# A change to a kernel

A Trainium2 kernel in raw Bass. Each change is traced through the code before it is run; then its result is given, and at the end why.

## The inputs

From the reference program:

~~~python
kernel_name = 'mk_seq_preln_d1_jaxref_r4_48b1ac'
~~~

The reference program's inputs, by name, type and shape:

~~~text
L0_attn_q_x: float32 [16, 512, 256]
L0_attn_ln1_w: float32 [256]
L0_attn_ln1_b: float32 [256]
L0_attn_wq: float32 [256, 256]
L0_attn_bq: float32 [256]
L0_attn_wk: float32 [256, 256]
L0_attn_bk: float32 [256]
L0_attn_wv: float32 [256, 256]
L0_attn_bv: float32 [256]
L0_attn_wo: float32 [256, 256]
L0_attn_bo: float32 [256]
L0_attn_ln2_w: float32 [256]
L0_attn_ln2_b: float32 [256]
L0_attn_fc_w: float32 [256, 1024]
L0_attn_fc_b: float32 [1024]
L0_attn_proj_w: float32 [1024, 256]
L0_attn_proj_b: float32 [256]
L0_ffn_gate_w: float32 [8, 256]
L0_ffn_w_up: float32 [8, 768, 256]
L0_ffn_w_down: float32 [8, 256, 384]
L0_ffn_sg_gate: float32 [384, 256]
L0_ffn_sg_up: float32 [384, 256]
L0_ffn_sg_down: float32 [256, 384]
~~~

## The kernel

This version passes the check below. Parts that the changes do not touch are left out, as marked.

~~~python
from contextlib import ExitStack
import concourse.bass as bass
from concourse import mybir
FP32 = mybir.dt.float32
BF16 = mybir.dt.bfloat16
INT32 = mybir.dt.int32
UINT32 = mybir.dt.uint32
ALU = mybir.AluOpType
ACT = mybir.ActivationFunctionType
AX = mybir.AxisListType
P = 128
TOKENS = 16 * 512
D = 256
KC = D // P
HEADS = 16
HD = D // HEADS
MLP = 4 * D
FCH = MLP // P
EXPERTS = 8
HALF = 384
HCH = HALF // P
TPB = 4
BLOCK = TPB * P
BLOCKS = TOKENS // BLOCK
EPS = 1e-5
REGION = TOKENS + P
SORTED_TILES = 2 * TOKENS // P + EXPERTS - 1
SPARE_TILES = EXPERTS
ROW = D + 4
C_TOK, C_W0, C_W1, C_E0 = D, D + 1, D + 2, D + 3
EXW = KC * 2 * HALF + HCH * D
POOL_TILE = 3
DVE_HEADS = 12
POOL_HEADS = HEADS - DVE_HEADS
ORDER = (POOL_TILE, 0, 1, 2)
POOL_STEPS, DVE_STEPS = 22, 76
HE = HD + 1
def build(nc, x, wqkv, b_tok, ln1w, ln1b, ln2w, ln2b, wo, fc_w, fc_b, proj_w, gate_w, sg_up, sg_down,
          experts, out):
    ctx = ExitStack()
    with ctx:
        def sb(name, shape, dt=FP32):
            return ctx.enter_context(nc.sbuf_tensor(name, shape, dt))
        def sem(name):
            return ctx.enter_context(nc.semaphore(name))
        x_blk = x.rearrange("(b t p) d -> b p t d", t=TPB, p=P)
        out_blk = out[0:TOKENS, :].rearrange("(b t p) d -> b p t d", t=TPB, p=P)
        rows_sorted = nc.dram_tensor("rows_sorted", [EXPERTS * REGION + SPARE_TILES * P, ROW], FP32,
# ... lines 49 to 70 left out
        prod = sb("prod", [P, HEADS * HE * HD])
# ... lines 72 to 82 left out
        rows = sb("rows", [P, TPB, ROW])
# ... lines 84 to 92 left out
        neg_1 = sb("neg_1", [P, 1])
        act_tmp = sb("act_tmp", [P, 4])
        top_v = sb("top_v", [P, TPB, 8])
        top_i = sb("top_i", [P, TPB, 8], UINT32)
        iota_e = sb("iota_e", [P, EXPERTS])
        iota_r = sb("iota_r", [P, EXPERTS])
        first2 = sb("first2", [P, 2, TPB])
        gap = sb("gap", [P, TPB])
        gap_e = sb("gap_e", [P, TPB])
        onehot = sb("onehot", [P, 2, TPB, EXPERTS])
        chosen = sb("chosen", [P, TPB, EXPERTS], BF16)
        free_row = sb("free_row", [P, EXPERTS])
        rank = sb("rank", [P, TPB, EXPERTS])
        slot_w = sb("slot_w", [P, 2, TPB, EXPERTS])
        slot = sb("slot", [P, 2 * TPB], INT32)
        tok = sb("tok", [P, TPB])
        pad_row = sb("pad_row", [P, ROW])
        pad_at = sb("pad_at", [P, EXPERTS], INT32)
        iota_p = sb("iota_p", [P, 1])
        def carver(buffer):
            used = [0]
            def piece(n):
                used[0] += n
                assert used[0] <= buffer.shape[1]
                return buffer[:, used[0] - n:used[0]]
            return piece
        piece, piece_pool = carver(prod), carver(prod_pool)
# ... lines 120 to 124 left out
        tab_e = piece(SORTED_TILES)
# ... lines 126 to 131 left out
        tok_i = [piece(1).bitcast(INT32) for _ in range(2)]
        w_tmp = piece(2)
        meta = piece(ROW - D)
        yg = [piece_pool(D) for _ in range(2)]
        tab_first = piece_pool(SORTED_TILES)
        iota_k = piece_pool(SORTED_TILES)
        bias_hi = prod_pool[:, 0:5 * D // 2].bitcast(BF16)
        def bank(name):
            return ctx.enter_context(nc.psum_tensor(name, [P, 512], FP32))
        p_xT, p_q0, p_q1, p_v, p_b0, p_b1, p_b2, p_b3 = (
            bank(n) for n in ("p_xT", "p_q0", "p_q1", "p_v", "p_b0", "p_b1", "p_b2", "p_b3"))
        p_qk = (p_q0, p_q1)
        def small(j):
            used = [D]
            def piece(n):
                used[0] += n
                assert used[0] <= 2 * D
                return p_qk[j][:, used[0] - n:used[0]]
            return (piece(2 * TPB).rearrange("p (t s) -> p t s", s=2),
                    piece(2 * TPB).rearrange("p (t s) -> p t s", s=2),
                    piece(2 * HEADS).rearrange("p (i h) -> p i h", i=2))
        mv_a, mv_b, _ = small(1)
        den = [small(j)[2] for j in range(2)]
        shared_bank = (p_b0, p_b2, p_b3)
        LOGITS, RANKS = 0, 2 * TPB * EXPERTS
        gate_bank, up_bank, y_bank = (p_q0, p_b0), (p_q1, p_b1), (p_b2, p_b3)
        weights_in = [sem(f"weights_in{j}") for j in range(3)]
        experts_in = sem("experts_in")
        pool_const = sem("pool_const")
        const_ready = sem("const_ready")
# ... lines 162 to 170 left out
        xnT_ready = sem("xnT_ready")
        qkv_psum = sem("qkv_psum")
        qkv_taken = sem("qkv_taken")
        feat_ready = sem("feat_ready")
        pq_free = sem("pq_free")
# ... lines 176 to 203 left out
        gap_ready = sem("gap_ready")
        gap_exp = sem("gap_exp")
        chosen_ready = sem("chosen_ready")
        ranks_psum = sem("ranks_psum")
        ranks_read = sem("ranks_read")
        slots_ready = sem("slots_ready")
# ... lines 210 to 216 left out
        dve_done = sem("dve_done")
# ... lines 218 to 222 left out
        tables_ready = sem("tables_ready")
# ... lines 224 to 230 left out
        g_act = sem("g_act")
        hg_ready = sem("hg_ready")
        hgT_psum = sem("hgT_psum")
        hgT_ready = sem("hgT_ready")
        y_psum = sem("y_psum")
        y_ready = sem("y_ready")
        added = sem("added")
        def wait(eng, s, value):
            if not isinstance(value, int) or value > 0:
                eng.wait_ge(s, value)
        def stand_alone(eng):
            eng.sem_inc(waits_passed, 1)
        class Chain:
            def __init__(self, eng, s):
                self.eng, self.s, self.base, self.n = eng, s, 0, 0
            def __call__(self, ins):
                self.later(ins)
                self.sync()
            def later(self, ins):
                self.n += 1
                ins.then_inc(self.s, 1)
                return self.n
            def reached(self, n):
                self.eng.wait_ge(self.s, self.base + n)
            def sync(self):
                self.eng.wait_ge(self.s, self.base + self.n)
            def enter(self, done, per_round):
                self.before, self.per_round = self.base + self.n, per_round
                self.base, self.n = self.before + done * per_round, 0
            def leave(self, rounds):
                assert self.n == self.per_round, f"{self.n} steps in a round"
                self.base, self.n = self.before + rounds * self.per_round, 0
        def announce(eng, ins, s, value):
            ins.then_inc(s, 1)
            eng.wait_ge(s, value)
        FIRST, LAST = 3, BLOCKS
        block = ctx.enter_context(nc.Block())
        @block.sync
        def _(sp):
            sp.dma_start(xin[:], x_blk[0]).then_inc(xin_loaded, 16)
            for dst, src in ((wqkv_sb, wqkv), (ln_sb[:, 0, :], ln1w), (ln_sb[:, 1, :], ln1b),
                             (ln_sb[:, 2, :], ln2w), (ln_sb[:, 3, :], ln2b), (fcb_sb, fc_b)):
                sp.dma_start(dst[:] if dst in (wqkv_sb, fcb_sb) else dst, src).then_inc(weights_in[0], 16)
            sp.dma_start(prod[:, 0:5 * D], b_tok.to_broadcast([P, 5 * D])).then_inc(weights_in[0], 16)
            for dst, src in ((wo_sb, wo), (fc_sb, fc_w), (proj_sb, proj_w)):
                sp.dma_start(dst[:], src).then_inc(weights_in[1], 16)
            for dst, src in ((gate_sb, gate_w), (sgup_sb, sg_up), (sgdn_sb, sg_down)):
                sp.dma_start(dst[:], src).then_inc(weights_in[2], 16)
            sp.wait_ge(const_ready, 1)
            sp.dma_start(rows_sorted[EXPERTS * REGION:, :].rearrange("(j p) d -> p j d", p=P),
                         pad_row[:].unsqueeze(1).to_broadcast([P, SPARE_TILES, ROW])
                         ).then_inc(init_stored, 16)
            sp.dma_start(out[TOKENS:TOKENS + P, :], pad_row[:, 0:D]).then_inc(init_stored, 16)
            def body(c, core, stage_b, tail):
                if stage_b:
                    wait(sp, x1_read, c - 1)
                    sp.dma_start(xres[:], x_blk[bass.ds(c - 1, 1)].rearrange("b p t d -> p (b t) d")
                                 ).then_inc(xres_loaded, 16)
                if core and (not isinstance(c, int) or c < BLOCKS - 1):
                    wait(sp, xT_psum, 4 * (c + 1))
                    sp.dma_start(xin[:], x_blk[bass.ds(c + 1, 1)].rearrange("b p t d -> p (b t) d")
                                 ).then_inc(xin_loaded, 16)
                if isinstance(c, int) and c in (1, 2):
                    for e in range((c - 1) * EXPERTS // 2, c * EXPERTS // 2):
                        sp.dma_start(exp_sb[:, e, :], experts[e]).then_inc(experts_in, 16)
                if tail:
                    wait(sp, out_ready, c - 1)
                    sp.dma_start(out_blk[bass.ds(c - 2, 1)].rearrange("b p t d -> p (b t) d"), x1[:]
                                 ).then_inc(out_stored, 16)
            for c in range(FIRST):
                body(c, True, c >= 1, c >= 2)
            with sp.Fori(FIRST, LAST - 1) as c:
                body(c, True, True, True)
            body(BLOCKS - 1, True, True, True)
            body(BLOCKS, False, True, True)
            sp.wait_ge(pads_at, 1)
            for e in range(EXPERTS):
                row = sp.value_load(pad_at[0:1, e:e + 1], min_val=0, max_val=EXPERTS * REGION - P)
                sp.dma_start(rows_sorted[bass.ds(row, P), :], pad_row[:]).then_inc(pads_stored, 16)
            sp.wait_ge(tables_ready, 1)
            sp.wait_ge(init_stored, 32)
            sp.wait_ge(pads_stored, 16 * EXPERTS)
            sp.wait_ge(scattered, 16 * 2 * TPB * BLOCKS)
            def load(k, j):
                row = sp.value_load(tab_row[0:1, bass.ds(k, 1)], min_val=0,
                                    max_val=EXPERTS * REGION + (SPARE_TILES - 1) * P)
                wait(sp, gT_psum, k - 1)
                wait(sp, xg_meta, k - 1)
                sp.dma_start(xg[j], rows_sorted[bass.ds(row, P), :]).then_inc(xg_loaded[j], 16)
            load(0, 0)
            load(1, 1)
            body(BLOCKS + 1, False, False, True)
            with sp.Fori(1, SORTED_TILES // 2) as m:
                load(2 * m, 0)
                load(2 * m + 1, 1)
            load(SORTED_TILES - 1, 0)
            sp.wait_ge(out_stored, 16 * BLOCKS)
            sp.wait_ge(added, 16 * SORTED_TILES)
        @block.gpsimd
        def _(pool):
            g = nc.gpsimd
            done = Chain(pool, pool_done)
            done(g.memset(ident[:], 0.0))
            g.affine_select(out=ident[:], in_=ident[:], compare_op=ALU.not_equal, fill=1.0, base=0,
                            pattern=[[-1, P]], channel_multiplier=1).then_inc(pool_const, 1)
            done(g.memset(ones_bf[:], 1.0))
            g.affine_select(out=before_bf[:], in_=ones_bf[:], compare_op=ALU.is_gt, fill=0.0, base=0,
                            pattern=[[1, P]], channel_multiplier=-1).then_inc(pool_const, 1)
            done(g.memset(v_pool[:], 1.0))
            g.iota(iota_e[:], [[1, EXPERTS]], base=0, channel_multiplier=0,
                   allow_small_or_imprecise_dtypes=True).then_inc(pool_const, 1)
            g.iota(iota_r[:], [[REGION, EXPERTS]], base=0, channel_multiplier=0,
                   allow_small_or_imprecise_dtypes=True).then_inc(pool_const, 1)
            g.iota(tok[:], [[P, TPB]], base=-BLOCK, channel_multiplier=1,
                   allow_small_or_imprecise_dtypes=True).then_inc(pool_const, 1)
            g.iota(iota_p[:], [[0, 1]], base=0, channel_multiplier=1,
                   allow_small_or_imprecise_dtypes=True).then_inc(pool_const, 1)
            def halve_once(at, w, n):
                done(g.tensor_tensor(prod_pool[:, at:at + n * w], prod_pool[:, at:at + n * w],
                                     prod_pool[:, at + n * w:at + 2 * n * w], ALU.add))
            def halve(dst, at=0, first=8):
                w = dst.shape[-1]
                n = first
                while n > 1:
                    halve_once(at, w, n)
                    n //= 2
                return g.tensor_tensor(dst, prod_pool[:, at:at + w], prod_pool[:, at + w:at + 2 * w], ALU.add)
            def heads(c, u):
                wait(pool, share_ready, 3 * c + u)
                n = HD * POOL_HEADS * HE
                at = HEADS * HE * HD // 2
                done(g.tensor_tensor(
                    prod_pool[:, at:at + n].rearrange("p (d h e) -> p d h e", d=HD, e=HE),
                    fq_pool[u % 2][:].rearrange("p h d -> p d h").unsqueeze(3)
                    .to_broadcast([P, HD, POOL_HEADS, HE]),
                    kvT[u % 2][:].rearrange("p e d -> p d e").unsqueeze(2)
                    .to_broadcast([P, HD, POOL_HEADS, HE]), ALU.mult))
                announce(pool, halve(qkv[u % 2][:, DVE_HEADS:, :].rearrange("p h e -> p (h e)"), at),
                         share_done, 3 * c + u)
            def scatter(c):
                wait(pool, slots_ready, c - 1)
                stand_alone(pool)
                done.later(g.tensor_scalar(tok[:], tok[:], float(BLOCK), None, ALU.add))
                done(g.tensor_copy(rows[:, :, C_E0], first2[:, 0, :]))
                stand_alone(pool)
                done(g.tensor_copy(rows[:, :, C_TOK], tok[:]))
                stand_alone(pool)
                for s in range(2):
                    for t in range(TPB):
                        pool.indirect_dma_start(
                            out=rows_sorted[:, :],
                            out_offset=bass.IndirectOffsetOnAxis(
                                ap=slot[:, s * TPB + t:s * TPB + t + 1], axis=0),
                            in_=rows[:, t, :], in_offset=None).then_inc(scattered, 16)
            def gate_shared(c):
                wait(pool, up_taken, 2 * HCH * (c - 1))
                announce(pool, g.tensor_tensor(sg_g, sg_g, sg_u, ALU.mult), shared_h, c - 1)
            def body(c, core, stage_b, tail):
                if tail and (core or stage_b):
                    gate_shared(c)
                if core:
                    wait(pool, feat_ready, 4 * c + 1)
                    done(g.tensor_tensor(
                        prod_pool[:].rearrange("p (h d e) -> p h d e", h=HEADS, d=HD),
                        fqk_pool[:, D:2 * D].rearrange("p (d h) -> p h d", d=HD).unsqueeze(3)
                        .to_broadcast([P, HEADS, HD, HE]),
                        v_pool[:].unsqueeze(2).to_broadcast([P, HEADS, HD, HE]), ALU.mult))
                    halve_once(0, HD * HE, 8)
                    heads(c, 1)
                    announce(pool, halve(kv_pool[:].rearrange("p d e -> p (d e)"), first=4), pool_v_used, c + 1)
                if tail:
                    scatter(c)
                if stage_b:
                    wait(pool, xres_loaded, 16 * c)
                    wait(pool, ln2_var, c)
                    announce(pool, g.tensor_tensor(xres[:], xres[:], xmid[:], ALU.add), xsum_ready, c)
                if core:
                    heads(c, 2)
                    announce(pool, g.tensor_tensor(
                        prod_pool[:].rearrange("p (d h e) -> p d h e", d=HD, h=HEADS),
                        fqk_pool[:, 0:D].rearrange("p (h d) -> p d h", h=HEADS).unsqueeze(3)
                        .to_broadcast([P, HD, HEADS, HE]),
                        kv_pool[:].unsqueeze(2).to_broadcast([P, HD, HEADS, HE]), ALU.mult),
                        pool_q_used, c + 1)
                    announce(pool, halve(qkv_pool[:].rearrange("p h e -> p (h e)")), pool_qkv, c + 1)
                    heads(c, 3)
# ... lines 417 to 419 left out
                done.enter(c - FIRST, POOL_STEPS)
                body(c, True, True, True)
                done.leave(LAST - FIRST)
            body(BLOCKS, False, True, True)
            g.iota(iota_k, [[1, SORTED_TILES]], base=0, channel_multiplier=0,
                   allow_small_or_imprecise_dtypes=True).then_inc(pool_const, 1)
            body(BLOCKS + 1, False, False, True)
            pool.wait_ge(out_stored, 16 * BLOCKS)
            pool.wait_ge(init_stored, 32)
            def add(k, j):
                pool.wait_ge(y_ready, k + 1)
                wait(pool, added, 16 * k)
                stand_alone(pool)
                pool.indirect_dma_start(out=out[:, :],
                                        out_offset=bass.IndirectOffsetOnAxis(ap=tok_i[j], axis=0),
                                        in_=yg[j], in_offset=None, compute_op=ALU.add).then_inc(added, 16)
            add(0, 0)
            add(1, 1)
            with pool.Fori(1, SORTED_TILES // 2) as m:
                add(2 * m, 0)
                add(2 * m + 1, 1)
            add(SORTED_TILES - 1, 0)
        @block.scalar
        def _(act):
            a = nc.scalar
            def take_x(c, u):
                n = 4 * c + u
                wait(act, xT_psum, n + 1)
                wait(act, qkv_psum, n - 1)
                for k in range(KC):
                    ins = a.activation(xnT[u % 2][:, k, :], p_xT[:, k * P:(k + 1) * P], ACT.Identity,
                                       bias=ln_sb[:, 1, k:k + 1], scale=ln_sb[:, 0, k:k + 1])
                ins.then_inc(xnT_ready, 1)
            def take_qkv(c, u):
                n = 4 * c + u
                wait(act, qkv_psum, n + 1)
                wait(act, feat_ready, n - 1)
                a.activation(eqk[u % 2][:], p_qk[u % 2][:], ACT.Exp, bias=neg_1[:, 0:1])
                if u == 0:
                    wait(act, pool_v_used, c)
                    ins = a.activation(v_pool[:, :, 0:HD],
                                       p_v[:, 0:D].rearrange("p (e h) -> p h e", h=HEADS), ACT.Copy)
                else:
                    wait(act, pq_free, n - 1)
                    ins = a.activation(v_dve[u % 2][:].rearrange("p e h -> p (e h)"), p_v[:, 0:D], ACT.Copy)
                ins.then_inc(qkv_taken, 1)
            def norm(dst, src, scales, ready):
                for t in range(TPB):
                    a.activation(dst(t), src(t), ACT.Identity, bias=scales[:, 1, t:t + 1],
                                 scale=scales[:, 0, t:t + 1]).then_inc(ready, 1)
            def norm_1(b):
                wait(act, ln1_scale, b + 1)
                norm(lambda t: xin[:, t, :], lambda t: xin[:, t, :], rs_a[:, 1:4:2], xhat_ready)
            def take_pair(c, banks, psum, ready):
                for k, bnk in enumerate(banks):
                    wait(act, psum, KC * (c - 1) + k + 1)
                    a.activation(bT[:, k, :], bnk[:], ACT.Copy).then_inc(ready, 1)
            def take_shared(c, parts):
                for n in parts:
                    wait(act, up_psum, 2 * HCH * (c - 1) + n + 1)
                    dst, func = ((sg_g, ACT.Silu), (sg_u, ACT.Copy))[n % 2]
                    a.activation(dst[:, n // 2, :], shared_bank[n % 3][:], func).then_inc(up_taken, 1)
            def table(func, at=1):
                a.activation(act_tmp[:, at:at + 1], act_tmp[:, 0:1], func)
            def body(c, core, stage_b, tail):
# ... lines 485 to 536 left out
                    table(ACT.Silu)
                    take_shared(c, range(3))
                if more:
                    take_qkv(c + 1, 1)
                if stage_b:
                    wait(act, gap_ready, c)
                    a.activation(gap_e[:], gap[:], ACT.Exp).then_inc(gap_exp, 1)
                    table(ACT.Silu, 2)
                    take_shared(c, range(3, 2 * HCH))
            act.wait_ge(pool_const, 3)
            act.wait_ge(tmp_ready, 1)
            wait(act, ln1_var, 1)
            a.activation(sq_a[:], sq_a[:], ACT.Sqrt).then_inc(ln1_std, 1)
# ... lines 550 to 561 left out
            def take_gT(k, j):
                act.wait_ge(gT_psum, k + 1)
                wait(act, gu_psum, k - 1)
                a.activation(xgT[j], p_xT[:, 0:D], ACT.Copy).then_inc(gT_ready, 1)
            def silu(k, j):
                act.wait_ge(gate_psum, k + 1)
                wait(act, hg_ready, k)
                a.activation(hact, gate_bank[j][:, 0:HALF], ACT.Silu).then_inc(g_act, 1)
            def weigh(k, j):
                act.wait_ge(y_psum, k + 1)
                wait(act, w_ready, k + 1)
                wait(act, added, 16 * (k - 1))
                a.activation(yg[j], y_bank[j][:, 0:D], ACT.Copy, scale=w_row[j]).then_inc(y_ready, 1)
            act.wait_ge(tables_ready, 1)
            take_gT(0, 0)
            silu(0, 0)
            take_gT(1, 1)
            def pair(k, j):
                silu(k, j)
                take_gT(k + 1, 1 - j)
                weigh(k - 1, 1 - j)
# ... lines 583 to 592 left out
        def _(dve):
            v = nc.vector
            done = Chain(dve, dve_done)
            def stats(src, mv):
                for t in range(TPB):
                    done.later(v.bn_stats(st6[:, t, :], src(t)))
                averages(mv)
            def averages(mv):
                done.sync()
                stand_alone(dve)
                for t in range(TPB):
                    done.later(v.bn_aggr(mv[:, t, :], st6[:, t, :]))
                done.sync()
            def ln1_stats(b):
                wait(dve, xin_loaded, 16 * (b + 1))
                stats(lambda t: xin[:, t, :], mv_a)
                done.later(v.tensor_scalar(sq_a[:, 0, :], mv_a[:, :, 1], 1.0, EPS, ALU.mult, ALU.add))
                v.tensor_scalar(sq_a[:, 1, :], mv_a[:, :, 1], 1.0 + EPS, EPS * EPS,
                                              ALU.mult, ALU.add).then_inc(ln1_var, 1)
            def ln1_scales(b):
                wait(dve, ln1_std, b + 1)
                done(v.reciprocal(rs_a[:, 0:2], sq_a[:]))
                v.scalar_tensor_tensor(rs_a[:, 2:4], mv_a[:, :, 0].unsqueeze(1).to_broadcast([P, 2, TPB]), -1.0,
                                       rs_a[:, 0:2], ALU.mult, ALU.mult).then_inc(ln1_scale, 1)
            def scales_b(std, scale, c):
                wait(dve, std, c)
                done(v.reciprocal(rs_b[:, 0], sq_b[:]))
                v.scalar_tensor_tensor(rs_b[:, 1, :], mv_b[:, :, 0], -1.0, rs_b[:, 0, :],
                                                     ALU.mult, ALU.mult).then_inc(scale, 1)
            def keep_scales(c):
                wait(dve, a_ready, TPB * c)
                wait(dve, ln1_scale, c + 1)
                v.tensor_reduce(a_scale[:], rs_a[:, 0:4:2].unsqueeze(3), AX.X, ALU.add).then_inc(scale_ready, 1)
            def features(c, u):
                n = 4 * c + u
                wait(dve, qkv_taken, n + 1)
                out = fqk_pool if u == 0 else p_qk[u % 2]
                v.scalar_tensor_tensor(out[:], eqk[u % 2][:], 1.0, p_qk[u % 2][:], ALU.min, ALU.max
                                       ).then_inc(feat_ready, 1)
                if u > 0:
                    dve.wait_ge(feat_ready, n + 1)
                    done.later(v.tensor_copy(fq_pool[u % 2][:].rearrange("p h d -> p (h d)"),
                                             p_qk[u % 2][:, DVE_HEADS * HD:D]))
            def kv_products(u):
                fk = p_qk[u % 2][:, D:2 * D].rearrange("p (d h) -> p d h", d=HD)
                done.later(v.tensor_reduce(kvT[u % 2][:, HD, :], fk, AX.X, ALU.add))
                done.later(v.tensor_tensor(
                    prod[:, 0:HD * HD * HEADS].rearrange("p (e d h) -> p e d h", e=HD, d=HD),
                    fk.unsqueeze(1).to_broadcast([P, HD, HD, HEADS]),
                    v_dve[u % 2][:].unsqueeze(2).to_broadcast([P, HD, HD, HEADS]), ALU.mult))
            def kv_sum(u, half):
                e = HD // 2
                return v.tensor_reduce(
                    kvT[u % 2][:, half * e:(half + 1) * e, :].rearrange("p e d -> p (e d)"),
                    prod[:, half * e * HD * HEADS:(half + 1) * e * HD * HEADS]
                    .rearrange("p (a h) -> p a h", h=HEADS), AX.X, ALU.add)
            def kv_sums_1(u):
                done.sync()
                done.later(kv_sum(u, 0))
            def kv_sums_2(c, u):
                done.sync()
                announce(dve, kv_sum(u, 1), share_ready, 3 * c + u)
            def q_products(c, u, free):
                done.sync()
                n = DVE_HEADS
                ins = v.tensor_tensor(
                    prod[:, 0:n * HE * HD].rearrange("p (h e d) -> p h e d", h=n, e=HE),
                    p_qk[u % 2][:, 0:n * HD].rearrange("p (h d) -> p h d", h=n).unsqueeze(2)
                    .to_broadcast([P, n, HE, HD]),
                    kvT[u % 2][:].unsqueeze(1).to_broadcast([P, n, HE, HD]), ALU.mult)
                if free:
                    announce(dve, ins, pq_free, 4 * c + u + 1)
                else:
                    done.later(ins)
            def q_sums(u):
                done.sync()
                n = DVE_HEADS
                done.later(v.tensor_reduce(
                    qkv[u % 2][:, 0:n].rearrange("p h e -> p (h e)"),
                    prod[:, 0:n * HE * HD].rearrange("p (a d) -> p a d", d=HD), AX.X, ALU.add))
            def divide_1(src, at):
                return done.later(v.tensor_scalar(at, src[:, :, HD], 1e-6, None, ALU.add))
            def divide_2(first, at):
                done.reached(first)
                return done.later(v.reciprocal(at, at))
            def divide_3(second, t, src, at):
                done.reached(second)
                return v.tensor_tensor(attn[:, t, :].rearrange("p (h e) -> p h e", h=HEADS),
                                       src[:, :, 0:HD], at.unsqueeze(2).to_broadcast([P, HEADS, HD]),
                                       ALU.mult)
            def divide_and_sum(c, u):
                done.sync()
                src, at = qkv[(u - 1) % 2], den[u % 2][:, 0]
                wait(dve, share_done, 3 * c + u - 1)
                wait(dve, attnT_psum, KC * c)
                first = divide_1(src, at)
                kv_sums_1(u)
                second = divide_2(first, at)
                done.later(divide_3(second, u - 2, src, at))
                kv_sums_2(c, u)
            def residual_1(c):
                wait(dve, a_ready, TPB * c)
                wait(dve, wo_psum, c)
                flat = xmid[:].rearrange("p t d -> p (t d)")
                for k, bnk in enumerate((p_b2, p_b3)):
                    done.later(v.tensor_tensor(flat[:, 512 * k:512 * k + 512],
                                               flat[:, 512 * k:512 * k + 512], bnk[:], ALU.add))
                done.sync()
                stats(lambda t: xmid[:, t, :], mv_b)
                v.tensor_scalar(sq_b[:], mv_b[:, :, 1], 1.0, EPS, ALU.mult, ALU.add).then_inc(ln2_var, 1)
            def residual_2(c):
                wait(dve, xsum_ready, c)
                wait(dve, out_stored, 16 * (c - 1))
                flat, res = (z[:].rearrange("p t d -> p (t d)") for z in (x1, xres))
                for k, bnk in enumerate((p_b0, p_b1)):
                    wait(dve, proj_psum, 2 * (c - 1) + k + 1)
                    done(v.tensor_tensor(flat[:, 512 * k:512 * k + 512],
                                         res[:, 512 * k:512 * k + 512], bnk[:], ALU.add))
                    for t in range(TPB // 2 * k, TPB // 2 * (k + 1)):
                        done.later(v.bn_stats(st6[:, t, :], x1[:, t, :]))
                averages(mv_b)
                v.tensor_scalar(sq_b[:], mv_b[:, :, 1], 1.0, EPS, ALU.mult, ALU.add).then_inc(x1_read, 1)
            def choose(c):
                wait(dve, logits_psum, c)
                stand_alone(dve)
                logit = [p_b1[:, LOGITS + t * EXPERTS:LOGITS + (t + 1) * EXPERTS] for t in range(TPB)]
                for t in range(TPB):
                    done.later(v.max(top_v[:, t, :], logit[t]))
                done.sync()
                stand_alone(dve)
                for t in range(TPB):
                    done.later(v.max_index(top_i[:, t, :], top_v[:, t, :], logit[t]))
                v.tensor_tensor(gap[:], top_v[:, :, 1], top_v[:, :, 0], ALU.subtract).then_inc(gap_ready, 1)
                wait(dve, scattered, 16 * 2 * TPB * (c - 1))
                done.sync()
                done(v.tensor_copy(first2[:], top_i[:, :, 0:2].rearrange("p t s -> p s t")))
                for s in range(2):
                    done.later(v.tensor_tensor(
                        onehot[:, s], iota_e[:].unsqueeze(1).to_broadcast([P, TPB, EXPERTS]),
                        first2[:, s, :].unsqueeze(2).to_broadcast([P, TPB, EXPERTS]), ALU.is_equal))
                done.sync()
                v.tensor_tensor(chosen[:], onehot[:, 0], onehot[:, 1], ALU.add).then_inc(chosen_ready, 1)
            def place(c):
                n = TPB * EXPERTS
                wait(dve, ranks_psum, c)
                done.later(v.tensor_tensor(
                    rank[:], p_b1[:, RANKS:RANKS + n].rearrange("p (t e) -> p t e", t=TPB),
                    free_row[:].unsqueeze(1).to_broadcast([P, TPB, EXPERTS]), ALU.add))
                done.sync()
                done.later(v.tensor_tensor(
                    slot_w[:].rearrange("p s t e -> p s (t e)"),
                    onehot[:].rearrange("p s t e -> p s (t e)"),
                    rank[:].rearrange("p t e -> p (t e)").unsqueeze(1).to_broadcast([P, 2, n]), ALU.mult))
                v.tensor_tensor(free_row[:], free_row[:], p_b1[:, RANKS + n:RANKS + n + EXPERTS],
                                              ALU.add).then_inc(ranks_read, 1)
                done.sync()
                with nc.allow_low_precision(reason="row numbers are whole and below 2^24"):
                    done.later(v.tensor_reduce(slot[:], slot_w[:].rearrange("p s t e -> p (s t) e"),
                                               AX.X, ALU.add))
            def weights(c):
                wait(dve, gap_exp, c)
                done(v.tensor_scalar(gap[:], gap_e[:], 1.0, None, ALU.add))
                done(v.reciprocal(rows[:, :, C_W0], gap[:]))
                v.tensor_tensor(rows[:, :, C_W1], gap_e[:], rows[:, :, C_W0], ALU.mult).then_inc(slots_ready, 1)
            def finish(c):
                wait(dve, down_psum, c - 1)
                flat = x1[:].rearrange("p t d -> p (t d)")
                done.later(v.tensor_tensor(flat[:, 0:512], flat[:, 0:512], p_b0[:], ALU.add))
                v.tensor_tensor(flat[:, 512:1024], flat[:, 512:1024], p_b1[:], ALU.add).then_inc(out_ready, 1)
            def body(c, core, stage_b, tail):
                last = isinstance(c, int) and c >= BLOCKS - 1
# ... lines 764 to 796 left out
                if core:
                    divide_and_sum(c, 3)
                    q_products(c, 3, True)
                    if not last:
                        wait(dve, pool_q_used, c + 1)
                        features(c + 1, 0)
                if stage_b:
                    choose(c)
                if core:
                    q_sums(3)
                    wait(dve, attnT_psum, KC * c)
                    wait(dve, pool_qkv, c + 1)
                    wait(dve, share_done, 3 * c + 3)
                    if not last:
                        dve.wait_ge(feat_ready, 4 * c + 5)
                    done.sync()
                    rest = ((qkv_pool, den[0][:, 0], POOL_TILE), (qkv[1], den[0][:, 1], 2))
                    ones = [divide_1(src, at) for src, at, _ in rest]
                    twos = [divide_2(first, rest[i][1]) for i, first in enumerate(ones)]
                    thirds = [divide_3(twos[i], t, src, at) for i, (src, at, t) in enumerate(rest)]
                    done.later(thirds[0])
                    announce(dve, thirds[1], attn_ready, c + 1)
                    done.sync()
                    if not last:
                        dve.sem_inc(pq_free, 1)
                if stage_b:
                    place(c)
                    weights(c)
            dve.wait_ge(pool_const, 4)
            ln1_stats(0)
            done(v.memset(neg_1[:], -1.0))
            announce(dve, v.memset(act_tmp[:], 0.0), tmp_ready, 1)
            ln1_scales(0)
            dve.wait_ge(weights_in[0], 16 * 7)
            dve.wait_ge(pool_const, 6)
            done(v.memset(bias_bf[:], 0.0))
            done(v.tensor_scalar(prod[:, 0:2 * D], prod[:, 0:2 * D], 1.0, None, ALU.add))
# ... lines 834 to 850 left out
            features(0, 0)
            dve.wait_ge(feat_ready, 1)
            dve.sem_inc(pq_free, 1)
            for c in range(FIRST):
# ... lines 855 to 865 left out
            done(v.tensor_copy(tiles_f, cnt_i))
            done(v.tensor_copy(tiles_to, tiles_f))
            for e in range(1, EXPERTS):
                done(v.tensor_tensor(tiles_to[:, e:e + 1], tiles_to[:, e:e + 1], tiles_to[:, e - 1:e], ALU.add))
            over = prod[:, 0:SORTED_TILES * EXPERTS].rearrange("p (k e) -> p k e", e=EXPERTS)
            wide = [P, SORTED_TILES, EXPERTS]
            dve.wait_ge(pool_const, 7)
            done(v.tensor_tensor(over, iota_k.unsqueeze(2).to_broadcast(wide),
                                 tiles_to.unsqueeze(1).to_broadcast(wide), ALU.is_ge))
            done(v.tensor_reduce(tab_e, over, AX.X, ALU.add))
            done(v.tensor_scalar(tab_ei, tab_e, float(EXPERTS - 1), None, ALU.min))
            done(v.tensor_tensor(over, over, tiles_f.unsqueeze(1).to_broadcast(wide), ALU.mult))
            done(v.tensor_reduce(tab_first, over, AX.X, ALU.add))
            done(v.tensor_tensor(tab_first, iota_k, tab_first, ALU.subtract))
            done(v.tensor_scalar(tab_first, tab_first, float(P), None, ALU.mult))
            v.scalar_tensor_tensor(tab_row, tab_e, float(REGION), tab_first, ALU.mult, ALU.add
                                   ).then_inc(tables_ready, 1)
            wait(dve, up_taken, 2 * HCH * BLOCKS)
            announce(dve, v.tensor_tensor(sg_g, sg_g, sg_u, ALU.mult), shared_h, BLOCKS)
            body(BLOCKS + 1, False, False, True)
            def keep_meta(k, j):
                dve.wait_ge(xg_loaded[j], 16 * (k // 2 + 1) if isinstance(k, int) else 8 * (k - j) + 16)
                announce(dve, v.tensor_copy(meta, xg[j][:, D:ROW]), xg_meta, k + 1)
            def meta_weights(k, j):
                wait(dve, added, 16 * (k - 1))
                tok_c, w0, w1, e0 = (meta[:, i - D:i - D + 1] for i in (C_TOK, C_W0, C_W1, C_E0))
                done.later(v.tensor_copy(tok_i[j], tok_c))
                done(v.tensor_tensor(w_tmp[:, 0:1], e0, tab_e[:, bass.ds(k, 1)], ALU.is_equal))
                done(v.scalar_tensor_tensor(w_tmp[:, 1:2], w_tmp[:, 0:1], 0.0, w1, ALU.is_equal, ALU.mult))
                announce(dve, v.scalar_tensor_tensor(w_row[j], w0, w_tmp[:, 0:1], w_tmp[:, 1:2],
                                                     ALU.mult, ALU.add), w_ready, k + 1)
            def gated(k, j):
                dve.wait_ge(g_act, k + 1)
                dve.wait_ge(gu_psum, k + 1)
                wait(dve, hgT_psum, k)
                announce(dve, v.tensor_tensor(hg, hact, up_bank[j][:, 0:HALF], ALU.mult), hg_ready, k + 1)
            def take_hT(k, j):
                dve.wait_ge(hgT_psum, k + 1)
                wait(dve, y_psum, k - 1)
                announce(dve, v.tensor_copy(hgT[j], p_v[:, 0:HALF]), hgT_ready, k + 1)
            def tile(k, j):
                keep_meta(k, j)
                gated(k, j)
                take_hT(k, j)
                meta_weights(k, j)
# ... lines 911 to 919 left out
        def _(pe):
            t_ = nc.tensor
            def project_x(c, u, part):
# ... lines 923 to 930 left out
                else:
                    wait(pe, xnT_ready, n + 1)
                    wait(pe, qkv_taken, n)
                    wait(pe, pq_free, n - 1)
                    parts = ((p_qk[u % 2], 0, 512), (p_v, 512, 768))
                    for bnk, lo, hi in parts:
# ... lines 937 to 944 left out
                    ins.then_inc(qkv_psum, 1)
            def transpose_block(src, banks, ready, tile_ready=None):
                for t in range(TPB):
                    if tile_ready:
                        tile_ready(t)
                    for k, bnk in enumerate(banks):
                        ins = t_.transpose(bnk[:, t * P:(t + 1) * P], src[:, t, k * P:(k + 1) * P], ident[:])
                        if t == TPB - 1:
                            ins.then_inc(ready, 1)
# ... lines 954 to 1049 left out
            def ranks(c):
                wait(pe, chosen_ready, c)
                for t in range(TPB + 1):
                    o = p_b1[:, RANKS + t * EXPERTS:RANKS + (t + 1) * EXPERTS]
                    for s in range(t):
                        ins = t_.matmul(o, ones_bf[:], chosen[:, s, :], start=s == 0, stop=s == TPB - 1)
                    if t < TPB:
                        t_.matmul(o, before_bf[:], chosen[:, t, :], start=t == 0, stop=True)
                ins.then_inc(ranks_psum, 1)
# ... lines 1059 to 1071 left out
            def expert(k):
                return pe.value_load(tab_ei[0:1, bass.ds(k, 1)], min_val=0, max_val=EXPERTS - 1)
            def exp_w(e, lo, hi):
                return exp_sb[:, bass.ds(e, 1), lo:hi].rearrange("p a n -> p (a n)")
            def gT(k, j):
                pe.wait_ge(xg_loaded[j], 16 * (k // 2 + 1) if isinstance(k, int) else 8 * (k - j) + 16)
                wait(pe, gT_ready, k)
                for c in range(KC):
                    ins = t_.transpose(p_xT[:, c * P:(c + 1) * P], xg[j][:, c * P:(c + 1) * P], ident[:])
                ins.then_inc(gT_psum, 1)
            def gate_up(k, j, e):
                pe.wait_ge(gT_ready, k + 1)
                wait(pe, hg_ready, k - 1)
                for bnk, lo, ready in ((gate_bank[j], 0, gate_psum), (up_bank[j], HALF, gu_psum)):
                    for c in range(KC):
                        at = c * 2 * HALF + lo
                        ins = t_.matmul(bnk[:, 0:HALF], xgT[j][:, c * P:(c + 1) * P],
                                        exp_w(e, at, at + HALF), start=c == 0, stop=c == KC - 1)
                    ins.then_inc(ready, 1)
            def hT(k, j):
                pe.wait_ge(hg_ready, k + 1)
                wait(pe, hgT_ready, k)
                for c in range(HCH):
                    ins = t_.transpose(p_v[:, c * P:(c + 1) * P], hg[:, c * P:(c + 1) * P], ident[:])
                ins.then_inc(hgT_psum, 1)
            def down(k, j, e):
                pe.wait_ge(hgT_ready, k + 1)
                wait(pe, y_ready, k - 1)
                for c in range(HCH):
                    at = KC * 2 * HALF + c * D
                    ins = t_.matmul(y_bank[j][:, 0:D], hgT[j][:, c * P:(c + 1) * P], exp_w(e, at, at + D),
                                    start=c == 0, stop=c == HCH - 1)
                ins.then_inc(y_psum, 1)
# ... lines 1105 to 1111 left out
            def step(k, j):
                gT(k + 1, 1 - j)
                down(k - 1, 1 - j, expert(k - 1))
                e = expert(k + 1)
                hT(k, j)
                gate_up(k + 1, 1 - j, e)
# ... lines 1118 to 1127 left out
def kernel(**inputs):
# ... lines 1129 to 1131 left out
    def get(name):
        return np.asarray(inputs["L0_" + name])
    def rows_of(w):
        return w.reshape(-1, P, w.shape[-1]).transpose(1, 0, 2)
    def inner(w):
        return w.reshape(-1, HEADS, HD).swapaxes(1, 2).reshape(w.shape)
# ... lines 1138 to 1162 left out
    for name, a in arrays.items():
        feeds[f"in_{name}"] = np.ascontiguousarray(a)
        args.append(nc.dram_tensor(f"in_{name}", list(a.shape), mybir.dt.from_np(a.dtype),
                                   kind="ExternalInput").ap())
    args.append(nc.dram_tensor("out_rows", [TOKENS + P, D], FP32, kind="ExternalOutput").ap())
# ... lines 1168 to 1171 left out
~~~

## The check

Each version is built for the chip and then run in the instruction-level simulator with its race detector on. The run must end, and the outputs must be finite and agree with the reference within bounds. A version can fail by a data race, a semaphore race, a deadlock, NaN or inf, wrong values, a read of memory that it has not written, or a refusal by the build. The simulator fills memory that was never written with NaN and refuses most reads of bytes that still belong to an earlier tile. The race detector takes semaphore waits and drains, with what follows from them, as order. Queue order serves between TensorE's matmuls and transposes, except in the row-tile case below; on another engine it does not order a compute instruction's write after an earlier compute instruction's read, whatever the distance. It also counts as data races, when nothing orders them, two engines on one PSUM bank and 32-partition quadrant, reads included; two matmuls from different row tiles of one tiling mode into one bank and quadrant; and two Pool instructions in which different Q7 cores both read or both write the same 16 partitions, the cores being counted from each operand's start partition. A wait on an engine's compute instruction covers its earlier compute instructions. Most reads of SBUF or PSUM bytes last written under another tensor's name are refused, padding included.

## Change 1, to the kernel above

~~~diff
--- before.py
+++ after.py
@@ -33,7 +33,7 @@
 DVE_HEADS = 12
 POOL_HEADS = HEADS - DVE_HEADS
 ORDER = (POOL_TILE, 0, 1, 2)
-POOL_STEPS, DVE_STEPS = 22, 76
+POOL_STEPS, DVE_STEPS = 21, 77
 HE = HD + 1
 def build(nc, x, wqkv, b_tok, ln1w, ln1b, ln2w, ln2b, wo, fc_w, fc_b, proj_w, gate_w, sg_up, sg_down,
           experts, out):
@@ -96,13 +96,10 @@
         top_i = sb("top_i", [P, TPB, 8], UINT32)
         iota_e = sb("iota_e", [P, EXPERTS])
         iota_r = sb("iota_r", [P, EXPERTS])
-        first2 = sb("first2", [P, 2, TPB])
         gap = sb("gap", [P, TPB])
-        gap_e = sb("gap_e", [P, TPB])
         onehot = sb("onehot", [P, 2, TPB, EXPERTS])
         chosen = sb("chosen", [P, TPB, EXPERTS], BF16)
         free_row = sb("free_row", [P, EXPERTS])
-        rank = sb("rank", [P, TPB, EXPERTS])
         slot_w = sb("slot_w", [P, 2, TPB, EXPERTS])
         slot = sb("slot", [P, 2 * TPB], INT32)
         tok = sb("tok", [P, TPB])
@@ -135,6 +132,8 @@
         yg = [piece_pool(D) for _ in range(2)]
         tab_first = piece_pool(SORTED_TILES)
         iota_k = piece_pool(SORTED_TILES)
+        iota_w = piece_pool(SORTED_TILES + 1)
+        tab_wait = piece_pool(SORTED_TILES + 1).bitcast(INT32)
         bias_hi = prod_pool[:, 0:5 * D // 2].bitcast(BF16)
         def bank(name):
             return ctx.enter_context(nc.psum_tensor(name, [P, 512], FP32))
@@ -152,6 +151,11 @@
                     piece(2 * HEADS).rearrange("p (i h) -> p i h", i=2))
         mv_a, mv_b, _ = small(1)
         den = [small(j)[2] for j in range(2)]
+        tail = p_xT[:, D:2 * D]
+        neg_top = tail[:, 0:TPB]
+        first2 = tail[:, 32:32 + 2 * TPB].rearrange("p (s t) -> p s t", s=2)
+        rank = tail[:, 48:48 + TPB * EXPERTS].rearrange("p (t e) -> p t e", t=TPB)
+        gap_e = tail[:, 80:80 + TPB]
         shared_bank = (p_b0, p_b2, p_b3)
         LOGITS, RANKS = 0, 2 * TPB * EXPERTS
         gate_bank, up_bank, y_bank = (p_q0, p_b0), (p_q1, p_b1), (p_b2, p_b3)
@@ -234,7 +238,7 @@
         hgT_ready = sem("hgT_ready")
         y_psum = sem("y_psum")
         y_ready = sem("y_ready")
-        added = sem("added")
+        added = [sem(f"added{j}") for j in range(2)]
         def wait(eng, s, value):
             if not isinstance(value, int) or value > 0:
                 eng.wait_ge(s, value)
@@ -325,7 +329,8 @@
                 load(2 * m + 1, 1)
             load(SORTED_TILES - 1, 0)
             sp.wait_ge(out_stored, 16 * BLOCKS)
-            sp.wait_ge(added, 16 * SORTED_TILES)
+            for j in range(2):
+                sp.wait_ge(added[j], 16 * ((SORTED_TILES + 1 - j) // 2))
         @block.gpsimd
         def _(pool):
             g = nc.gpsimd
@@ -370,8 +375,7 @@
             def scatter(c):
                 wait(pool, slots_ready, c - 1)
                 stand_alone(pool)
-                done.later(g.tensor_scalar(tok[:], tok[:], float(BLOCK), None, ALU.add))
-                done(g.tensor_copy(rows[:, :, C_E0], first2[:, 0, :]))
+                done(g.tensor_scalar(tok[:], tok[:], float(BLOCK), None, ALU.add))
                 stand_alone(pool)
                 done(g.tensor_copy(rows[:, :, C_TOK], tok[:]))
                 stand_alone(pool)
@@ -423,19 +427,30 @@
             body(BLOCKS, False, True, True)
             g.iota(iota_k, [[1, SORTED_TILES]], base=0, channel_multiplier=0,
                    allow_small_or_imprecise_dtypes=True).then_inc(pool_const, 1)
+            g.iota(iota_w, [[16, (SORTED_TILES + 1) // 2], [16, 2]], base=0, channel_multiplier=0,
+                   allow_small_or_imprecise_dtypes=True).then_inc(pool_const, 1)
             body(BLOCKS + 1, False, False, True)
             pool.wait_ge(out_stored, 16 * BLOCKS)
             pool.wait_ge(init_stored, 32)
+            pool.wait_ge(tables_ready, 1)
             def add(k, j):
+                if isinstance(k, int):
+                    before = 16 * ((k + 1) // 2)
+                else:
+                    before = pool.value_load(tab_wait[0:1, bass.ds(k, 1)], min_val=16,
+                                             max_val=8 * (SORTED_TILES + 1))
                 pool.wait_ge(y_ready, k + 1)
-                wait(pool, added, 16 * k)
+                wait(pool, added[j], 16 * (k // 2) if isinstance(k, int) else 8 * (k - j))
+                wait(pool, added[1 - j], before)
                 stand_alone(pool)
                 pool.indirect_dma_start(out=out[:, :],
                                         out_offset=bass.IndirectOffsetOnAxis(ap=tok_i[j], axis=0),
-                                        in_=yg[j], in_offset=None, compute_op=ALU.add).then_inc(added, 16)
+                                        in_=yg[j], in_offset=None, compute_op=ALU.add).then_inc(added[j], 16)
             add(0, 0)
             add(1, 1)
-            with pool.Fori(1, SORTED_TILES // 2) as m:
+            add(2, 0)
+            add(3, 1)
+            with pool.Fori(2, SORTED_TILES // 2) as m:
                 add(2 * m, 0)
                 add(2 * m + 1, 1)
             add(SORTED_TILES - 1, 0)
@@ -540,7 +555,7 @@
                     take_qkv(c + 1, 1)
                 if stage_b:
                     wait(act, gap_ready, c)
-                    a.activation(gap_e[:], gap[:], ACT.Exp).then_inc(gap_exp, 1)
+                    a.activation(gap_e, gap[:], ACT.Exp).then_inc(gap_exp, 1)
                     table(ACT.Silu, 2)
                     take_shared(c, range(3, 2 * HCH))
             act.wait_ge(pool_const, 3)
@@ -570,7 +585,7 @@
             def weigh(k, j):
                 act.wait_ge(y_psum, k + 1)
                 wait(act, w_ready, k + 1)
-                wait(act, added, 16 * (k - 1))
+                wait(act, added[j], 16 * (k // 2) if isinstance(k, int) else 8 * (k - j))
                 a.activation(yg[j], y_bank[j][:, 0:D], ACT.Copy, scale=w_row[j]).then_inc(y_ready, 1)
             act.wait_ge(tables_ready, 1)
             take_gT(0, 0)
@@ -718,31 +733,35 @@
                 logit = [p_b1[:, LOGITS + t * EXPERTS:LOGITS + (t + 1) * EXPERTS] for t in range(TPB)]
                 for t in range(TPB):
                     done.later(v.max(top_v[:, t, :], logit[t]))
+                done.later(v.tensor_reduce(neg_top, p_b1[:, LOGITS:LOGITS + TPB * EXPERTS]
+                                           .rearrange("p (t e) -> p t e", t=TPB), AX.X, ALU.max, negate=True))
                 done.sync()
                 stand_alone(dve)
                 for t in range(TPB):
                     done.later(v.max_index(top_i[:, t, :], top_v[:, t, :], logit[t]))
-                v.tensor_tensor(gap[:], top_v[:, :, 1], top_v[:, :, 0], ALU.subtract).then_inc(gap_ready, 1)
+                v.tensor_tensor(gap[:], top_v[:, :, 1], neg_top, ALU.add).then_inc(gap_ready, 1)
                 wait(dve, scattered, 16 * 2 * TPB * (c - 1))
                 done.sync()
-                done(v.tensor_copy(first2[:], top_i[:, :, 0:2].rearrange("p t s -> p s t")))
-                for s in range(2):
-                    done.later(v.tensor_tensor(
-                        onehot[:, s], iota_e[:].unsqueeze(1).to_broadcast([P, TPB, EXPERTS]),
-                        first2[:, s, :].unsqueeze(2).to_broadcast([P, TPB, EXPERTS]), ALU.is_equal))
-                done.sync()
-                v.tensor_tensor(chosen[:], onehot[:, 0], onehot[:, 1], ALU.add).then_inc(chosen_ready, 1)
+                done.later(v.tensor_copy(rows[:, :, C_E0], top_i[:, :, 0]))
+                done(v.tensor_copy(first2, top_i[:, :, 0:2].rearrange("p t s -> p s t")))
+                wide = [P, 2, TPB, EXPERTS]
+                done(v.tensor_tensor(onehot[:], first2.unsqueeze(3).to_broadcast(wide),
+                                     iota_e[:].unsqueeze(1).unsqueeze(1).to_broadcast(wide), ALU.is_equal))
+                with nc.allow_low_precision(reason="zeros and ones"):
+                    v.tensor_reduce(chosen[:].rearrange("p t e -> p (t e)"),
+                                    onehot[:].rearrange("p s t e -> p (t e) s"), AX.X, ALU.add
+                                    ).then_inc(chosen_ready, 1)
             def place(c):
                 n = TPB * EXPERTS
                 wait(dve, ranks_psum, c)
                 done.later(v.tensor_tensor(
-                    rank[:], p_b1[:, RANKS:RANKS + n].rearrange("p (t e) -> p t e", t=TPB),
+                    rank, p_b1[:, RANKS:RANKS + n].rearrange("p (t e) -> p t e", t=TPB),
                     free_row[:].unsqueeze(1).to_broadcast([P, TPB, EXPERTS]), ALU.add))
                 done.sync()
                 done.later(v.tensor_tensor(
                     slot_w[:].rearrange("p s t e -> p s (t e)"),
                     onehot[:].rearrange("p s t e -> p s (t e)"),
-                    rank[:].rearrange("p t e -> p (t e)").unsqueeze(1).to_broadcast([P, 2, n]), ALU.mult))
+                    rank.rearrange("p t e -> p (t e)").unsqueeze(1).to_broadcast([P, 2, n]), ALU.mult))
                 v.tensor_tensor(free_row[:], free_row[:], p_b1[:, RANKS + n:RANKS + n + EXPERTS],
                                               ALU.add).then_inc(ranks_read, 1)
                 done.sync()
@@ -751,9 +770,9 @@
                                                AX.X, ALU.add))
             def weights(c):
                 wait(dve, gap_exp, c)
-                done(v.tensor_scalar(gap[:], gap_e[:], 1.0, None, ALU.add))
+                done(v.tensor_scalar(gap[:], gap_e, 1.0, None, ALU.add))
                 done(v.reciprocal(rows[:, :, C_W0], gap[:]))
-                v.tensor_tensor(rows[:, :, C_W1], gap_e[:], rows[:, :, C_W0], ALU.mult).then_inc(slots_ready, 1)
+                v.tensor_tensor(rows[:, :, C_W1], gap_e, rows[:, :, C_W0], ALU.mult).then_inc(slots_ready, 1)
             def finish(c):
                 wait(dve, down_psum, c - 1)
                 flat = x1[:].rearrange("p t d -> p (t d)")
@@ -869,7 +888,7 @@
                 done(v.tensor_tensor(tiles_to[:, e:e + 1], tiles_to[:, e:e + 1], tiles_to[:, e - 1:e], ALU.add))
             over = prod[:, 0:SORTED_TILES * EXPERTS].rearrange("p (k e) -> p k e", e=EXPERTS)
             wide = [P, SORTED_TILES, EXPERTS]
-            dve.wait_ge(pool_const, 7)
+            dve.wait_ge(pool_const, 8)
             done(v.tensor_tensor(over, iota_k.unsqueeze(2).to_broadcast(wide),
                                  tiles_to.unsqueeze(1).to_broadcast(wide), ALU.is_ge))
             done(v.tensor_reduce(tab_e, over, AX.X, ALU.add))
@@ -878,6 +897,12 @@
             done(v.tensor_reduce(tab_first, over, AX.X, ALU.add))
             done(v.tensor_tensor(tab_first, iota_k, tab_first, ALU.subtract))
             done(v.tensor_scalar(tab_first, tab_first, float(P), None, ALU.mult))
+            same = prod[:, SORTED_TILES * EXPERTS:SORTED_TILES * (EXPERTS + 1)]
+            done(v.memset(same[:, 0:1], 0.0))
+            done(v.tensor_tensor(same[:, 1:], tab_e[:, 1:], tab_e[:, :SORTED_TILES - 1], ALU.is_equal))
+            done(v.scalar_tensor_tensor(same, tab_e, float(EXPERTS), same, ALU.is_lt, ALU.mult))
+            done(v.scalar_tensor_tensor(tab_wait[:, 0:SORTED_TILES], same, -16.0, iota_w[:, 0:SORTED_TILES],
+                                        ALU.mult, ALU.add))
             v.scalar_tensor_tensor(tab_row, tab_e, float(REGION), tab_first, ALU.mult, ALU.add
                                    ).then_inc(tables_ready, 1)
             wait(dve, up_taken, 2 * HCH * BLOCKS)
@@ -887,7 +912,7 @@
                 dve.wait_ge(xg_loaded[j], 16 * (k // 2 + 1) if isinstance(k, int) else 8 * (k - j) + 16)
                 announce(dve, v.tensor_copy(meta, xg[j][:, D:ROW]), xg_meta, k + 1)
             def meta_weights(k, j):
-                wait(dve, added, 16 * (k - 1))
+                wait(dve, added[j], 16 * (k // 2) if isinstance(k, int) else 8 * (k - j))
                 tok_c, w0, w1, e0 = (meta[:, i - D:i - D + 1] for i in (C_TOK, C_W0, C_W1, C_E0))
                 done.later(v.tensor_copy(tok_i[j], tok_c))
                 done(v.tensor_tensor(w_tmp[:, 0:1], e0, tab_e[:, bass.ds(k, 1)], ALU.is_equal))
~~~

### Trace

1. Hunks in order.
- `POOL_STEPS, DVE_STEPS` go from 22, 76 to 21, 77.
- The SBUF tensors `first2`, `gap_e`, `rank` are removed.
- `iota_w` and `tab_wait` (136 words each) are carved from `prod_pool`.
- `neg_top`, `first2`, `rank`, `gap_e` become views of `p_xT[:, 256:512]`, at columns 256, 288, 304, 336 of PSUM bank `p_xT`.
- `added` becomes two semaphores, by tile parity; SP's final waits follow.
- Pool `scatter` loses the `C_E0` copy.
- Pool gains the `iota_w` iota, a `tables_ready` wait, a second `added` wait per `add`, and two more unrolled adds.
- ACT's Exp writes `gap_e` in PSUM; `weigh` waits on `added[j]`.
- DVE `choose` gains the `neg_top` reduce, the `C_E0` copy, one one-hot op and a reduce for `chosen`.
- `place` and `weights` use the PSUM views.
- `pool_const` wait goes 7 to 8; `same` and `tab_wait` are built; `meta_weights` waits on `added[j]`.

2. Step counts. Pool `scatter` had three chain increments and now has two, so 21 agrees. DVE `choose` had 4 + 4 + 1 + 2 = 11. It now has 4 max, 1 reduce, 4 max_index, the `C_E0` copy, the `first2` copy and the one-hot: 12. So 77 agrees. `pool_const` counts six early increments, `iota_k` and `iota_w`: 8.

3. Name `tail`. The new `tail` in `build` is shadowed by the parameter of each `body(c, core, stage_b, tail)`. The four views are taken at once, so the shadowing is harmless.

4. Operand legality. The Trainium skill, "PSUM — Partial Sum Buffer", allows VectorE one PSUM tensor input and only 4-byte PSUM writes, and bars GpSimd and DMA from PSUM.
- `neg_top` reduce: one input, fp32 output.
- `gap`: `top_v` in SBUF, `neg_top` in PSUM.
- One-hot: `first2` in PSUM, `iota_e` in SBUF.
- `rank`: `p_b1` in PSUM, `free_row` in SBUF.
- `slot_w`: `onehot` in SBUF, `rank` in PSUM.
- `C_W1`: `gap_e` in PSUM, `rows` in SBUF.
Pool no longer reads `first2`, and the scatter DMA reads only `rows` and `slot`. Every operand is legal. Each view is written under `p_xT` before its first read in the same round.

5. Who else uses bank `p_xT` in the block loop? The bank is `[P, 512]` fp32, one 2 KiB bank on all four quadrants. `take_x` reads `p_xT[:, k * P:(k + 1) * P]` on ACT after `wait(act, xT_psum, n + 1)`, and PE's transposes fill those columns. Disjoint columns do not help: the check counts two engines on one bank and quadrant as a race. Three engines now meet here, and each pair needs an order.

6. DVE against ACT's Exp, with c = 1. DVE writes `neg_top`, reads it in the `gap` op and increments `gap_ready` to 1. ACT passes `wait(act, gap_ready, c)` and writes `gap_e` into `p_xT[:, 336:340]`, incrementing `gap_exp`. That wait covers DVE only up to the `gap` op. After it DVE runs:
- `wait(dve, scattered, 0)`, skipped by `wait` at c = 1;
- `done.sync()`;
- `v.tensor_copy(rows[:, :, C_E0], ...)`;
- `v.tensor_copy(first2, ...)`, a write to `p_xT[:, 288:296]`;
- the one-hot op, a read of it.
Is the `first2` write ordered with the Exp? ACT's wait on `gap_ready` alone does not put the Exp after it. For the Exp to be before it, DVE needs a wait that follows the Exp. Between `gap_ready` and `first2` the waits are `scattered` and DVE's own chain. The only printed `gap_exp` wait is the first line of `weights(c)`, after `choose(c)` and `place(c)`. So the Exp is not ordered before the write, and `choose` is printed whole, so no omitted line falls between; the Exp can be ordered after it only where `take_qkv(c + 1, 1)` runs first and its `qkv_psum` wait follows `chosen_ready`.

7. Later rounds. At c = 2 `scattered` must reach 16·8·1 = 128, at c = 9 1024, at c = 16 1920. The value 128(c − 1) is met by the scatter that waited `slots_ready` at c − 1, raised by `weights(c - 1)`. That follows the Exp of round c − 1, not of round c. No round orders its Exp before the write, and in rounds 15 and 16, with no `take_qkv(c + 1, 1)` before the Exp, the pair is unordered.

8. `rank` in `place(c)`, columns 304 to 335. It follows `wait(dve, ranks_psum, c)`; PE's `ranks` waits `chosen_ready`, which comes from DVE. DVE's waits in between (`attnT_psum`, `pool_qkv`, `share_done`, `feat_ready` at 4c + 5) come from PE, Pool and DVE. `features(c + 1, 0)` ran before `choose(c)`, so its `qkv_taken` wait precedes the Exp. Unless PE's omitted lines wait on `up_taken` parts 3 to 5 before `ranks`, this is a second unordered pair with the Exp.

9. PE transposes and `take_x` against the DVE tail accesses. `project_x` and the bodies are partly left out, so this pair is not decided here. The `gap_e` reads in `weights` are closed against the Exp by `wait(dve, gap_exp, c)`.

10. The moved `C_E0` write. It stands after `wait(dve, scattered, ...)`, so the previous scatter's reads of `rows` are complete. Pool's `wait(pool, slots_ready, c - 1)` is on a later DVE instruction and covers the write. The `done.sync()` before it covers `top_i`. This access is ordered both ways.

11. Parity counts. `SORTED_TILES` = 128 + 7 = 135: even tiles 68, odd 67, matching `(136 - j) // 2`. `iota_w[2m + i]` = 16(m + i), so k = 4 gives 32 and k = 5 gives 48, equal to 16·((k + 1)//2). For k = 5, j = 1, `added[0]` ≥ 48 means tiles 0, 2, 4 landed; with `same` = 1 it is 32, tiles 0 and 2. `added[j]` ≥ 8(k − j) means tile k − 2 landed: 32 at k = 5, 1072 at k = 134. The smallest loaded value is 32 − 16 = 16 and the largest 1072, inside 16..1088. `weigh` and `meta_weights` wait for tile k − 2, the last reader of `yg[j]` and `tok_i[j]`. No wait is unreachable.

12. Overlapping adds. With `same` = 1, tiles k − 1 and k are in flight together. Their real tokens differ within one expert, and the `is_lt` term excludes spare tiles. An earlier tile of one expert is full, so it holds no pad rows; disjointness then rests on the loaded indices. `added[1 - j]` may be moving while Pool waits on the lower value, but each semaphore has one DMA in flight, so each multiple of 16 is met by one tile only. Any trouble here comes after block 16.

13. Space and tables. `prod_pool` holds 4352 words (from `HEADS * HD * HE`); printed pieces are 512 + 270 + 272 = 1054. `same` ends at 135·9 = 1215 in `prod`; whether it overlaps a live `piece` depends on left-out lines 120 to 131.

14. Weighing. The build should accept the operands and counts. The first certain fault is step 6: ACT's write of `gap_e` and DVE's write of `first2` on bank `p_xT`, unordered on every schedule in rounds 15 and 16. Possible conflicts from steps 8 and 9 are of the same kind. The expert-phase questions come later. The forecast is a PSUM bank data race.

Verdict before the run: it fails with a data race (chance of passing: 3 in 100).

### Result

The version failed with a data race.

~~~text
PsumBankConflict: PSUM bank conflict (core 0): PE WRITE(p_xT) and the earlier DVE READ(p_xT) both use PSUM bank 0, partitions 0-31, and nothing orders them: the earlier instruction is DVE instruction #181 and engine PE is only synchronized with DVE instructions through #172.
Prior Instruction I-1989 : DVE TensorTensor wait:S[dve_done]>=142 out=[dt.float32@slot_w_set:[[64, 128], [1, 64]]] in=[dt.float32@onehot_set:[[64, 128], [1, 64]], dt.float32@p_xT_set+304:[[512, 128], [0, 2], [1, 32]]] op=AluOpType.mult  update:S[dve_done]++1
Current Instruction I-3229 :  PE Matmult wait:S[xnT_ready]>=10 out=[dt.float32@p_xT_set:[[512, 128], [1, 128]]] in=[dt.float32@ident_set:[[128, 128], [1, 128]], dt.float32@xin_set+256:[[1024, 128], [1, 128]]] start_tensor_calc=True stop_tensor_calc=True is_transpose=True tile_size=(128, 128) tile_position=(0, 0) 
~~~

## Trying a fix

The message pairs a PE transpose into `p_xT[:, 0:128]`, waiting on `xnT_ready` 10, with DVE instruction #181, waiting on `dve_done` 142. The latter reads `p_xT` at 304: `rank`, in the `slot_w` product of `place`. PE is synchronized with DVE only through #172. `xin_set+256` is token tile 1, so likely step 2 of block 2, beside `place(1)`. The line `tail = p_xT[:, D:2 * D]` put the router's scratch in a bank that PE refills for projections. This is the pair step 9 left open; step 6's race remains too, in rounds 15 and 16. DVE scratch belongs in `p_b1`: it writes between `logits_psum` and `chosen_ready`, or after `ranks_psum`, and `ranks_read` follows the `slot_w` product. ACT's Exp has no order with `place`'s accesses to `rank`, so `gap_e` goes to SBUF.

~~~diff
--- before.py
+++ after.py
@@ -152,9 +152,9 @@
         mv_a, mv_b, _ = small(1)
         den = [small(j)[2] for j in range(2)]
-        tail = p_xT[:, D:2 * D]
+        tail = p_b1[:, D:2 * D]
         neg_top = tail[:, 0:TPB]
         first2 = tail[:, 32:32 + 2 * TPB].rearrange("p (s t) -> p s t", s=2)
         rank = tail[:, 48:48 + TPB * EXPERTS].rearrange("p (t e) -> p t e", t=TPB)
-        gap_e = tail[:, 80:80 + TPB]
+        gap_e = sb("gap_e", [P, TPB])[:]
         shared_bank = (p_b0, p_b2, p_b3)
         LOGITS, RANKS = 0, 2 * TPB * EXPERTS
~~~

Router scratch leaves `p_xT`; in `p_b1` the existing logits and ranks handshakes bracket its DVE accesses, and columns 256 to 335 miss logits and ranks. `gap_e` costs 16 bytes per partition, less than the original tensors took. Left-out PE lines likely wait on `ranks_read` before reusing `p_b1`. Remaining risks are hidden: `same` may overlap a live piece of `prod`, and the overlapping accumulating scatters may be called a race on `out`. Chance of passing: 77 in 100.

The patched version passed the check.

The run confirms that the scratch can live in `p_b1` with `gap_e` in SBUF; the forecast's two feared faults did not appear, and the patched version was not run on a chip. The patch cures the fault without a new wait, and gives up only the PSUM place of `gap_e`. That PE reuses `p_b1` only behind `ranks_read` was a guess at left-out lines, marked likely. Moving `gap_e` was not tested alone.

## Why change 1 failed

The rule is in the message and in the Trainium skill, "PSUM — Partial Sum Buffer": two engines may not use one bank and quadrant at once, even on disjoint columns. Before the change `rank` lay in SBUF, so PE's refill of `p_xT` needed no order with `place`; the change moved it and added no PE wait. On a chip, an overlap in time raises `PSUM_COLLISION` and the reader mostly gets wrong data (not run).

The trace in hindsight. The outcome was reached through a different pair on the same bank. Step 5 decided it: three engines on `p_xT`, each pair needing an order. Step 14 put step 6's pair first, but the first conflict reported is a PE transpose against DVE's read of `rank`. Step 9 named PE's transposes against the DVE tail accesses but left them open, because `project_x` is partly left out; the message settles this pair as unordered. Step 6's pair, the Exp writing `gap_e` against the `first2` write, has no order in rounds 15 and 16, but no run reports it. The patched version lacks the conflict, since `gap_e` is back in SBUF. Step 8 rested on left-out PE lines and stays open for the failing version.

To carry over. When a change moves small tensors into spare columns of a PSUM bank, list every other engine that uses that bank in the same 32-partition quadrants, PE's next write included. For each pair find what orders the other engine's earlier accesses before the first new access, and its later ones after the last.
